# A change to a kernel

A Trainium2 kernel in raw Bass. Each change is traced through the code before it is run; then its result is given, and at the end why.

## The inputs

From the reference program:

~~~python
kernel_name = 'mk_xattn_ffn_d1_seqx_r8_b8fdf1'
~~~

The reference program's inputs, by name, type and shape:

~~~text
x: float32 [64, 64, 128]
ctx_1024: float32 [64, 64, 128]
L0_xattn_Wq: float32 [128, 128]
L0_xattn_bq: float32 [128]
L0_xattn_Wkv: float32 [256, 128]
L0_xattn_bkv: float32 [256]
L0_xattn_q_gamma: float32 [8]
L0_xattn_k_gamma: float32 [8]
L0_ffn_w1: float32 [128, 512]
L0_ffn_b1: float32 [512]
L0_ffn_w2: float32 [512, 128]
L0_ffn_b2: float32 [128]
~~~

## The kernel

This version passes the check below. Parts that the changes do not touch are left out, as marked.

~~~python
from contextlib import ExitStack
import numpy as np
import concourse.bass as bass
from concourse import mybir
F32 = mybir.dt.float32
F16 = mybir.dt.float16
I32 = mybir.dt.int32
ALU = mybir.AluOpType
ACT = mybir.ActivationFunctionType
AX = mybir.AxisListType
P = 128
BATCH, SEQ, DIM = 64, 64, 128
TOKENS = BATCH * SEQ
HEADS, DH = 16, 8
FF = 512
TILES = TOKENS // P
STEPS = TILES // 2
PAIRS = HEADS // 2
ROWS = 32
KT = HEADS * ROWS // P
SIDE = 2 * HEADS * ROWS
K_BASE = SIDE + ROWS
VW = 16
GT = 4
GROUPS = TILES // GT
GTOK = GT * P
CH = FF // P
UNITS = 2
UW = CH // UNITS * GTOK
SAFE_SCORE = 60.0
LOWEST_SHIFT = -60000.0
LN_EPS = 1e-5
RMS_EPS = 1.1920928955078125e-07
FIX = 256.0
ROUND = 12582912.0
SEG = 64
def xattn_ffn(nc, x_d, ctx_d, wq_d, bq_d, wkv_d, bkv_d, gq_d, gk_d, w1_d, b1_d, w2_d, b2_d, out_d):
# ... lines 38 to 41 left out
    w2_v = w2_d.rearrange("(c p) d -> p c d", p=P)
    def runs(n, count):
        return not isinstance(n, int) or 0 <= n < count
    ctx = ExitStack()
    with ctx:
        def sb(name, shape, dt=F32):
            return ctx.enter_context(nc.sbuf_tensor(name, shape, dt))
        def ps(name, shape, dt=F32):
            return ctx.enter_context(nc.psum_tensor(name, shape, dt))
# ... lines 51 to 59 left out
        wq_raw = sb("wq_raw", [P, DIM])
        wkv_raw = sb("wkv_raw", [P, 2, DIM])
        wqT = sb("wqT", [P, DIM])
        wqgT = sb("wqgT", [P, DIM])
        wkT = sb("wkT", [P, HEADS, DH])
        wvT = sb("wvT", [P, 2, 4, 2, DH])
        bkv_rep = sb("bkv_rep", [P, 2 * DIM])
        bv_rep = sb("bv_rep", [P, 4, 2, DH])
        gq_rep = sb("gq_rep", [P, DH])
        gk_rep = sb("gk_rep", [P, DH])
        gqk = sb("gqk", [P, DH])
        w1 = sb("w1", [P, FF])
        w2 = sb("w2", [P, CH, DIM])
        B_Q, B_QG, B_K, B_1, B_2, B_END = 0, DIM, 2 * DIM, 3 * DIM, 3 * DIM + FF, 4 * DIM + FF
        BR = 96
        b_q = sb("b_q", [BR, DIM])
        b_rows = sb("b_rows", [BR, B_END])
        b_rest = sb("b_rest", [BR, B_END])
        b_parts = sb("b_parts", [P, B_END], F16)
        x_all = sb("x_all", [P, TOKENS])
        c_in = [sb(f"c_in{k}", [P, 2, DIM]) for k in range(2)]
        stats = [sb(f"stats{k}", [P, 4, 3]) for k in range(2)]
        stats_guard = sb("stats_guard", [P, 6])
        moments = sb("moments", [P, 1, 2])
        var_eps = sb("var_eps", [P, 4])
        rstd = [sb(f"rstd{k}", [P, 4]) for k in range(2)]
        xn2_all = sb("xn2_all", [P, TOKENS])
        xn = sb("xn", [P, 2, DIM])
        xcT = sb("xcT", [P, 2, 2, P])
        qk_sq = sb("qk_sq", [P, 2, 2, DIM])
        ms = sb("ms", [P, 4 * HEADS])
        ms_ln = sb("ms_ln", [P, 4 * HEADS])
        rms_inv = sb("rms_inv", [P, 4 * HEADS])
        qk_hat = sb("qk_hat", [P, 2, 2, DIM])
        parts = [sb(f"parts{k}", [P, 2 * K_BASE + 32], F16) for k in range(2)]
        def side(buf, which):
            return parts[buf][:, K_BASE * which:K_BASE * which + SIDE]
        def slot(buf, which, n):
            return side(buf, which).rearrange("p (g s d) -> p g s d", s=4, d=DH)[:, :, n, :]
        def both(buf, offset, stride):
            return parts[buf][:, offset:offset + 2 * stride].rearrange("p (w r) -> p w r", w=2)[:, :, 0:SIDE].rearrange(
                "p w (g s d) -> p w g s d", s=4, d=DH)
        high_slots = [both(buf, 0, K_BASE + DH)[:, :, :, 0:2, :] for buf in range(2)]
        low_slot = [both(buf, 2 * DH, K_BASE - 2 * DH)[:, :, :, 0, :] for buf in range(2)]
        partsT = [sb(f"partsT{buf}", [P, 2, 2, KT, P], F16) for buf in range(2)]
        probs = [sb(f"probs{i}", [P, 2, 2, P]) for i in range(4)]
        v_blk = [sb(f"v_blk{k}", [P, 4, PAIRS, 2, VW]) for k in range(4)]
        outT = sb("outT", [P, 2, 2, P])
        den_inv = sb("den_inv", [P, 2 * HEADS])
        attn = sb("attn", [P, 2 * DIM])
        gqk_sq = sb("gqk_sq", [P, DH])
        bound_sq = sb("bound_sq", [P, 1])
        minus_max = sb("minus_max", [P, TILES * HEADS], F16)
        row_max = sb("row_max", [P, 4, KT])
        x_guard = sb("x_guard", [P, DIM])
        c_guard = sb("c_guard", [P, DIM])
        xn_guard = sb("xn_guard", [P, 1, DIM])
        x2T = [sb(f"x2T{k}", [P, GTOK]) for k in range(2)]
        hz = [sb(f"hz{u}", [P, UW]) for u in range(UNITS)]
        seg0 = [sb(f"seg0{u}", [P, UW]) for u in range(UNITS)]
        frac = [sb(f"frac{u}", [P, UW], I32) for u in range(UNITS)]
        g_lo = [sb(f"g_lo{k}", [P, UW]) for k in range(3)]
        y_raw = [sb(f"y_raw{u}", [P, UW]) for u in range(UNITS)]
        act_q = [sb(f"act_q{u}", [P, UW // GTOK, GTOK]) for u in range(UNITS)]
        banks_p = ps("banks_p", [P, 1536])
        bank_in = banks_p[:, 0:512]
        g_hi = banks_p[:, 512:1536]
        bank_qk = banks_p[:, 512:1024]
        bank_qkT = banks_p[:, 1024:1536].bitcast(F16)
        bank_o = ps("bank_o", [P, 512])
        banks_s = [ps(f"banks_s{t}", [P, 1024]) for t in range(2)]
        def bank_s(i):
            return banks_s[i // 2][:, 512 * (i % 2):512 * (i % 2 + 1)]
        names = """wqkv_loaded small_loaded ffw_loaded identity_set identity_ready consts_set consts_ready pick_set
            b_zeroed v_zeroed parts_zeroed blocks_set w_transposed wq_ready w_ready setup_dve gqk_ready bq_ready bqk_ready ffn_ready
            x_loaded c_loaded c_free ln_stats ln_var ln_rstd xn_centred xn_ready
            in_t in_t_copied qk_proj qk_squared ms_ready ms_logged rms_ready qk_normed
            hi_ready shift_ready lo_ready parts_t0 parts_t1 scores_ready probs_ready v_proj v_evac
            pv_done outT_copied out_back den_ready attn_ready x1_ready
            bound_sq_ready g_done g_loaded g_stats g_moments g_var g_rstd g_centred g_xn g_in_t g_in_copied
            g_qk g_squared g_ms g_logged g_rms g_normed  g_high g_parts_t g_parts_copied g_scores g_max
            ln2_stats xn2_ready x2_t x2_t_copied h_first hz_first h_proj hz_ready
            seg_ready frac_ready glo_ready ghi_ready rise_ready slope_done gelu0_done gelu1_done actq0_ready actq1_ready
            actq0_used ff_proj ffr_ready y_ready y_stored tail_sum tail_act tail_proj tail_rounded tail_ready""".split()
        S = {n: ctx.enter_context(nc.semaphore(n)) for n in names}
        def wait(eng, name, value):
            if not isinstance(value, int) or value > 0:
                eng.wait_ge(S[name], value)
        def wait_alone(eng, name, value):
            wait(eng, name, value)
            if not isinstance(value, int):
                eng.nop(nofuse=True)
        block = ctx.enter_context(nc.Block())
        SAFE_BITS = int(np.float32((SAFE_SCORE / DH) ** 2).view(np.int32))
        def guarded(eng, tile_stages):
            eng.wait_ge(S["bound_sq_ready"], 1)
            bits = eng.value_load(bound_sq[0:1, 0:1].bitcast(I32))
            with eng.If(bits > SAFE_BITS):
                with eng.Fori(0, TILES) as t:
                    tile_stages(t)
                eng.wait_ge(S["g_done"], TILES + 1)
        def tok(step_or_group, tile, tiles_per):
            return bass.ds((step_or_group * tiles_per + tile) * P, P)
        @block.sync
        def _(sp):
            def load_x(s):
                wait(sp, "x_loaded", s * 16)
                sp.dma_start(x_all[:, bass.ds(s * 2 * P, 2 * P)].rearrange("p (t d) -> p t d", t=2),
                             x_tok[:, bass.ds(s * 2, 2), :]).then_inc(S["x_loaded"], 16)
            def load_c(s, par):
                wait(sp, "c_loaded", s * 16)
                wait(sp, "c_free", s * 16 if not isinstance(s, int) or s > 1 else 0)
                sp.dma_start(c_in[par][:], c_tok[:, bass.ds(s * 2, 2), :]).then_inc(S["c_loaded"], 16)
# ... lines 173 to 186 left out
            def guard(t):
                sp.wait_ge(S["g_done"], t + 1)
                sp.dma_start(x_guard[:], x_tok[:, t, :]).then_inc(S["g_loaded"], 16)
                sp.dma_start(c_guard[:], c_tok[:, t, :]).then_inc(S["g_loaded"], 16)
            def turn_parts(s):
                sp.wait_ge(S["hi_ready"], s + 1)
                sp.wait_ge(S["shift_ready"], s + 1)
                sp.wait_ge(S["lo_ready"], s + 1)
                wait(sp, "scores_ready", 4 * (s - 1))
                for which in range(2):
                    sp.dma_start_transpose(partsT[s % 2][:, which, :, :, :].rearrange("p t k n -> p (t k) n"),
                                           side(s % 2, which)).then_inc(S[f"parts_t{s % 2}"], 16)
            guarded(sp, guard)
            for s in range(STEPS):
                if runs(s + 2, STEPS):
                    load_c(s + 2, s % 2)
                if runs(s + 4, STEPS):
                    load_x(s + 4)
                turn_parts(s)
            for g in range(0, GROUPS - 1):
                sp.wait_ge(S["y_ready"], g + 1)
                sp.dma_start(out_tok[:, bass.ds(g * GT, GT), :],
                             x_all[:, bass.ds(g * GTOK, GTOK)].rearrange("p (t d) -> p t d", t=GT)).then_inc(S["y_stored"], 16)
            t0 = TILES - GT
            sp.wait_ge(S["tail_ready"], 1)
            sp.dma_start(out_tok[:, t0:t0 + 2, :], x_all[:, P * t0:P * (t0 + 2)].rearrange("p (t d) -> p t d", t=2)).then_inc(S["y_stored"], 16)
            sp.wait_ge(S["tail_ready"], 2)
            sp.dma_start(out_tok[:, t0 + 2:t0 + 4, :], x_all[:, P * (t0 + 2):P * (t0 + 4)].rearrange("p (t d) -> p t d", t=2)).then_inc(S["y_stored"], 16)
            sp.wait_ge(S["y_stored"], 16 * (GROUPS + 1))
        @block.gpsimd
        def _(pool):
# ... lines 218 to 224 left out
            def centre(out, x, mean, n, done):
                return g.tensor_tensor(out, x.rearrange("p (t d) -> p t d", t=n), mean.to_broadcast([P, n, DIM]), ALU.subtract).then_inc(S[done], 1)
            def scale(out, by, n, done):
                return g.tensor_tensor(out, out, by.unsqueeze(2).to_broadcast([P, n, DIM]), ALU.mult).then_inc(S[done], 1)
            def norms(i):
                first, second = runs(i + 2, STEPS), runs(i - 4, STEPS)
                cols = slice(0 if first else 2, 4 if second else 2)
                st, rs = stats[i % 2], rstd[i % 2]
                if first:
                    wait(pool, "ln_stats", i + 3)
                    wait(pool, "in_t", i + 2)
                if second:
                    wait(pool, "ln2_stats", i - 3)
                wait(pool, "xn2_ready", 2 * (i - 5))
                wait(pool, "ln_rstd", i + 2)
                g.tensor_scalar(var_eps[:, cols], st[:, cols, 2], 1.0 / DIM, LN_EPS, ALU.mult, ALU.add).then_inc(S["ln_var"], 1)
                if first:
                    centre(xn[:], x_all[:, (i + 2) * 2 * P:(i + 3) * 2 * P], st[:, 0:2, 1:2], 2, "xn_centred")
                pool.wait_ge(S["ln_var"], i + 3)
                g.tensor_tensor(rs[:, cols], var_eps[:, cols], minus_half[:, cols], ALU.pow).then_inc(S["ln_rstd"], 1)
                if first:
                    pool.wait_ge(S["xn_centred"], i + 3)
                    pool.wait_ge(S["ln_rstd"], i + 3)
                    scale(xn[:], rs[:, 0:2], 2, "xn_ready")
            def lows(s):
                wait(pool, "hi_ready", s + 1)
                wait(pool, f"parts_t{s % 2}", 32 * (s // 2))
                g.tensor_tensor(low_slot[s % 2], qk_hat[:].rearrange("p w t (h d) -> p w (t h) d", d=DH), high_slots[s % 2][:, :, :, 0, :],
                                ALU.subtract).then_inc(S["lo_ready"], 1)
            def residual(s):
                wait(pool, "attn_ready", s + 1)
                xs = x_all[:, bass.ds(s * 2 * P, 2 * P)]
                g.tensor_tensor(xs, xs, attn[:], ALU.add).then_inc(S["x1_ready"], 1)
            def step(i):
                norms(i)
                if runs(i + 1, STEPS):
                    lows(i + 1)
                if runs(i - 2, STEPS):
                    residual(i - 2)
            g.tensor_copy(ident16[:], ident[:]).then_inc(S["consts_ready"], 1)
# ... lines 265 to 285 left out
            def guard(t):
                wait_alone(pool, "g_moments", t + 1)
                g.tensor_scalar(var_eps[:, 0:1], moments[:, :, 1], 1.0, LN_EPS, ALU.mult, ALU.add).then_inc(S["g_var"], 1)
                centre(xn_guard[:], x_guard[:], moments[:, :, 0:1], 1, "g_centred")
                pool.wait_ge(S["g_var"], t + 1)
                g.tensor_tensor(rstd[1][:, 0:1], var_eps[:, 0:1], minus_half[:, 0:1], ALU.pow).then_inc(S["g_rstd"], 1)
                pool.wait_ge(S["g_centred"], t + 1)
                pool.wait_ge(S["g_rstd"], t + 1)
                scale(xn_guard[:], rstd[1][:, 0:1], 1, "g_xn")
            guarded(pool, guard)
            step(-1)
# ... lines 297 to 306 left out
            def f_interpolate(gr, u):
                n = UNITS * gr + u
                wait(pool, "slope_done", n + 1)
                if gr + 1 < GROUPS:
                    wait(pool, "frac_ready", n + UNITS + 1)
                else:
                    wait(pool, "actq1_ready", gr)
                g.tensor_tensor(y_raw[u][:], g_lo[n % 3][:], y_raw[u][:], ALU.add).then_inc(S[f"gelu{u}_done"], 1)
# ... lines 315 to 323 left out
        def _(act):
            a = nc.scalar
            for dst, src in ((wq_raw[:], wq_d), (wkv_raw[:], wkv_v)):
                act.dma_start(dst, src).then_inc(S["wqkv_loaded"], 16)
            act.dma_start(b_q[:], bq_d.unsqueeze(0).to_broadcast([BR, DIM])).then_inc(S["small_loaded"], 16)
            a.preload_act_table_set("natural_log_exp_and_others")
            def copy_in(s):
                wait(act, "in_t", s + 1)
                wait(act, "v_proj", s)
                a.activation(xcT[:].rearrange("p a t n -> p (a t n)"), bank_in, ACT.Copy).then_inc(S["in_t_copied"], 1)
            def square(s):
                wait(act, "qk_proj", s + 1)
                wait(act, "ms_ready", s)
                a.activation(qk_sq[:].rearrange("p w t d -> p w (t d)"),
                             banks_p[:, 256:1280].rearrange("p (w r) -> p w r", w=2)[:, :, 0:2 * DIM], ACT.Square).then_inc(S["qk_squared"], 1)
            def rms(s):
                wait(act, "ms_ready", s + 1)
                a.activation(ms_ln[:], ms[:], ACT.Ln, bias=rms_eps[:], scale=1.0 / DH).then_inc(S["ms_logged"], 1)
                wait(act, "ms_logged", s + 1)
                wait(act, "qk_normed", s)
                a.activation(rms_inv[:], ms_ln[:], ACT.Exp, scale=-0.5).then_inc(S["rms_ready"], 1)
            def copy_outT(s):
                wait(act, "pv_done", s + 1)
                wait(act, "out_back", s)
                a.activation(outT[:].rearrange("p t g n -> p (t g n)"), bank_o[:], ACT.Copy).then_inc(S["outT_copied"], 1)
            def exps(s, i):
                wait(act, "scores_ready", 4 * s + i + 1)
                wait(act, "pv_done", s)
                a.activation(probs[i][:].rearrange("p t g n -> p (t g n)"), bank_s(i), ACT.Exp).then_inc(S["probs_ready"], 1)
            def step(s):
                if runs(s + 1, STEPS):
                    square(s + 1)
                    rms(s + 1)
                if runs(s - 2, STEPS):
                    copy_outT(s - 2)
                if runs(s + 2, STEPS):
                    copy_in(s + 2)
                if runs(s - 1, STEPS):
                    for i in range(4):
                        exps(s - 1, i)
            act.wait_ge(S["setup_dve"], 5)
            def guard(t):
                act.wait_ge(S["g_in_t"], t + 1)
                a.activation(xcT[:, :, 0, :], bank_in[:, 0:2 * P].rearrange("p (a n) -> p a n", a=2), ACT.Copy).then_inc(S["g_in_copied"], 1)
                act.wait_ge(S["g_qk"], t + 1)
                a.activation(qk_sq[:, 0, :, :],
                             banks_p[:, 256:1024].rearrange("p (w r) -> p w r", w=2)[:, :, 0:DIM], ACT.Square).then_inc(S["g_squared"], 1)
                act.wait_ge(S["g_ms"], t + 1)
                a.activation(ms_ln[:, 0:2 * HEADS], ms[:, 0:2 * HEADS], ACT.Ln, bias=rms_eps[:], scale=1.0 / DH).then_inc(S["g_logged"], 1)
                act.wait_ge(S["g_logged"], t + 1)
                a.activation(rms_inv[:, 0:2 * HEADS], ms_ln[:, 0:2 * HEADS], ACT.Exp, scale=-0.5).then_inc(S["g_rms"], 1)
                act.wait_ge(S["g_parts_t"], t + 1)
                a.activation(partsT[0][:, :, 0, :, :].rearrange("p w k n -> p w (k n)"), bank_qkT.rearrange("p (w r) -> p w r", w=2), ACT.Copy).then_inc(S["g_parts_copied"], 1)
            guarded(act, guard)
            for s in range(-2, STEPS - 1):
                step(s)
            def copy_x2(gr):
                wait(act, "x2_t", gr + 1)
                wait(act, "h_proj", UNITS * (gr - 1))
                a.activation(x2T[gr % 2][:], bank_in, ACT.Copy).then_inc(S["x2_t_copied"], 1)
            def round_hidden(gr, u):
                n = UNITS * gr + u
                wait(act, "h_proj", n + 1)
                wait(act, "frac_ready", n - 1)
                a.activation(hz[u][:], banks_s[u][:], ACT.Identity, bias=round_c[:]).then_inc(S["hz_ready"], 1)
            def gelu_low(gr, u):
                n = UNITS * gr + u
                wait(act, "seg_ready", n + 1)
                if n >= 3:
                    wait(act, f"gelu{(n - 3) % 2}_done", (n - 3) // 2 + 1)
                a.activation(g_lo[n % 3][:], seg0[u][:], ACT.Gelu, bias=gelu_lo[:], scale=1.0 / FIX).then_inc(S["glo_ready"], 1)
            def gelu_high(gr, u):
                n = UNITS * gr + u
                wait(act, "slope_done", n)
                if n == 0:
                    act.wait_ge(S["hz_first"], 1)
                a.activation(g_hi, seg0[u][:], ACT.Gelu, bias=gelu_hi[:], scale=1.0 / FIX).then_inc(S["ghi_ready"], 1)
            def round_out_ff(gr):
                wait(act, "ff_proj", gr + 1)
                a.activation(bank_o[:], bank_o[:], ACT.Identity, bias=round_out[:]).then_inc(S["ffr_ready"], 1)
            def unit(stage, n):
                if n < UNITS * GROUPS:
                    stage(n // UNITS, n % UNITS)
            def group(gr):
                n = UNITS * gr
                unit(gelu_high, n + 1)
                unit(gelu_low, n + 2)
                unit(round_hidden, n + 3)
                if gr >= 1:
                    round_out_ff(gr - 1)
                unit(gelu_high, n + 2)
                unit(gelu_low, n + 3)
                unit(round_hidden, n + 4)
                if gr + 3 < GROUPS:
                    copy_x2(gr + 3)
            last = STEPS - 1
            copy_x2(0)
            step(last)
            copy_x2(1)
            copy_outT(last - 1)
            for i in range(4):
                exps(last, i)
            a.preload_act_table(ACT.Gelu)
            gelu_low(0, 0)
            round_hidden(0, 1)
            gelu_high(0, 0)
            copy_outT(last)
            gelu_low(0, 1)
            round_hidden(1, 0)
            copy_x2(2)
            for gr in range(GROUPS):
                group(gr)
            for half in range(2):
                act.wait_ge(S["tail_proj"], half + 1)
                y = banks_s[0][:, GTOK * half:GTOK * half + 2 * DIM]
                a.activation(y, y, ACT.Identity, bias=round_out[:]).then_inc(S["tail_rounded"], 1)
        @block.vector
        def _(dve):
            v = nc.vector
            for dst, value in ((rms_eps, RMS_EPS), (round_c, ROUND), (round_out, ROUND / FIX),
                               (gelu_lo, -ROUND / FIX), (gelu_hi, (SEG - ROUND) / FIX)):
                v.memset(dst[:], value).then_inc(S["setup_dve"], 1)
            v.memset(b_parts[:], 0.0).then_inc(S["b_zeroed"], 1)
            v.memset(minus_max[:], 0.0).then_inc(S["g_done"], 1)
            def clear_v(k):
                v.memset(v_blk[k][:, :, :, :, :].rearrange("p b q h e -> p (b q h e)"), 0.0).then_inc(S["v_zeroed"], 1)
            def by_token(s):
                return x_all[:, bass.ds(s * 2 * P, 2 * P)].rearrange("p (t d) -> p d t", t=2)
            def ln_statistics(s):
                wait(dve, "x_loaded", (s + 1) * 16)
                wait(dve, "xn_ready", s - 1)
                v.bn_stats(stats[s % 2][:, 0:2, :].rearrange("p t e -> p (t e)"), by_token(s)).then_inc(S["ln_stats"], 1)
            def ln2_statistics(s):
                wait(dve, "x1_ready", s + 1)
                wait(dve, "xn2_ready", 2 * (s - 1))
                v.bn_stats(stats[s % 2][:, 2:4, :].rearrange("p t e -> p (t e)"), by_token(s)).then_inc(S["ln2_stats"], 1)
            def norm_x2(s):
                wait(dve, "ln_rstd", s + 7)
                for t in range(2):
                    v.tensor_scalar(xn2_all[:, tok(s, t, 2)], x_all[:, tok(s, t, 2)], stats[s % 2][:, 2 + t, 1:2], rstd[s % 2][:, 2 + t:3 + t],
                                    ALU.subtract, ALU.mult).then_inc(S["xn2_ready"], 1)
            def mean_square(s):
                wait(dve, "qk_squared", s + 1)
                wait(dve, "ms_logged", s)
                v.tensor_reduce(ms[:], qk_sq[:].rearrange("p w t (h d) -> p (w t h) d", d=DH), AX.X, ALU.add).then_inc(S["ms_ready"], 1)
            def normalise(s):
                wait(dve, "rms_ready", s + 1)
                wait(dve, "lo_ready", s)
                wait(dve, "hi_ready", s)
                v.tensor_tensor(qk_hat[:].rearrange("p w t (h d) -> p (w t h) d", d=DH),
                                bank_qk.rearrange("p (e d) -> p e d", d=DH),
                                rms_inv[:].unsqueeze(2).to_broadcast([P, 4 * HEADS, DH]), ALU.mult).then_inc(S["qk_normed"], 1)
            def highs(s):
                if isinstance(s, int) and s == 0:
                    dve.wait_ge(S["parts_zeroed"], 5)
                wait(dve, "qk_normed", s + 1)
                wait(dve, f"parts_t{s % 2}", 32 * (s // 2))
                hat = qk_hat[:].rearrange("p w t (h d) -> p w (t h) d", d=DH)
                v.tensor_copy(high_slots[s % 2], hat.unsqueeze(3).to_broadcast([P, 2, 2 * HEADS, 2, DH])).then_inc(S["hi_ready"], 1)
                v.tensor_copy(slot(s % 2, 0, 3)[:, :, 0].rearrange("p (t k i) -> p t k i", t=2, i=4),
                              minus_max[:, bass.ds(s * 2 * HEADS, 2 * HEADS)].rearrange("p (t i k) -> p t k i", t=2, i=4)).then_inc(S["shift_ready"], 1)
            def bias_v(s, par):
                wait(dve, "v_proj", s + 1)
                wait(dve, "pv_done", s - 3)
                if isinstance(s, int) and s == 2:
                    dve.wait_ge(S["blocks_set"], 8)
                for half in range(2):
                    rows = slice(64 * half, 64 * half + 64)
                    v.tensor_tensor(v_blk[par][rows, :, :, half, 0:DH],
                                    bank_in[rows, 0:4 * 64].rearrange("p (b q d) -> p b q d", b=4, d=DH),
                                    bv_rep[rows, :, :, :].rearrange("p i g d -> p (i g) d").unsqueeze(1).to_broadcast([64, 4, PAIRS, DH]),
                                    ALU.add).then_inc(S["v_evac"], 1)
            def heads_out(s):
                wait(dve, "out_back", s + 1)
                wait(dve, "x1_ready", s)
                o = bank_o[:].rearrange("p (c e) -> p c e", e=VW)
                v.reciprocal(den_inv[:], o[:, :, DH]).then_inc(S["den_ready"], 1)
                wait(dve, "den_ready", s + 1)
                v.tensor_tensor(attn[:].rearrange("p (c d) -> p c d", d=DH), o[:, :, 0:DH],
                                den_inv[:].unsqueeze(2).to_broadcast([P, 2 * HEADS, DH]), ALU.mult).then_inc(S["attn_ready"], 1)
            def step(s, par):
                if runs(s + 1, STEPS):
                    mean_square(s + 1)
                if runs(s - 3, STEPS):
                    ln2_statistics(s - 3)
                if runs(s + 1, STEPS):
                    bias_v(s + 1, (par + 1) % 4)
                    normalise(s + 1)
                    highs(s + 1)
                if runs(s - 2, STEPS):
                    heads_out(s - 2)
                if runs(s - 4, STEPS):
                    norm_x2(s - 4)
                if runs(s + 3, STEPS):
                    ln_statistics(s + 3)
            clear_v(0)
            step(-3, 1)
            clear_v(1)
            dve.wait_ge(S["w_transposed"], 1)
            for gg in range(2):
                v.tensor_copy(wqT[:].rearrange("p (g f i d) -> p g i f d", g=2, f=2, d=DH)[:, gg],
                              bank_qk[:, 64 * gg:64 * gg + 64].rearrange("p (i f d) -> p i f d", f=2, d=DH)).then_inc(S["wq_ready"], 1)
            for gg in range(2):
                kvT = bank_qk[:, DIM + DIM * gg:2 * DIM + DIM * gg].rearrange("p (h d e) -> p h d e", d=DH, e=2)
                for half in range(2):
                    v.tensor_copy(wkT[:, 8 * gg + 4 * half:8 * gg + 4 * half + 4, :], kvT[:, half::2, :, 0]).then_inc(S["w_ready"], 1)
                    v.tensor_copy(wvT[:, half, :, gg, :], kvT[:, half::2, :, 1]).then_inc(S["w_ready"], 1)
            done = 5
            def setup(instruction, then=True):
                nonlocal done
                instruction.then_inc(S["setup_dve"], 1)
                done += 1
                if then:
                    dve.wait_ge(S["setup_dve"], done)
            def bias_parts(cols, stage, ready):
                if stage == 0:
                    setup(v.tensor_copy(b_parts[0:BR, cols], b_rows[:, cols]))
                elif stage == 1:
                    setup(v.tensor_tensor(b_rest[0:64, cols], b_rows[0:64, cols], b_parts[0:64, cols], ALU.subtract))
                elif stage == 2:
                    setup(v.tensor_copy(b_parts[0:64, cols], b_rest[0:64, cols]))
                elif stage == 3:
                    setup(v.tensor_tensor(b_rest[0:32, cols], b_rest[0:32, cols], b_parts[0:32, cols], ALU.subtract))
                else:
                    v.tensor_copy(b_parts[0:32, cols], b_rest[0:32, cols]).then_inc(S[ready], 1)
            dve.wait_ge(S["small_loaded"], 16 * 4)
            dve.wait_ge(S["b_zeroed"], 1)
            kv = bkv_rep[:].rearrange("p (h d e) -> p h d e", d=DH, e=2)
            v.scalar_tensor_tensor(gqk[:], gq_rep[:], float(DH) ** -0.5, gk_rep[:], ALU.mult, ALU.mult).then_inc(S["gqk_ready"], 1)
            for gg in range(2):
                at = B_Q + 64 * gg
                v.tensor_copy(b_rows[:, at:at + 64].rearrange("p (f i d) -> p f i d", f=2, d=DH),
                              b_q[:, 64 * gg:64 * gg + 64].rearrange("p (i f d) -> p f i d", f=2, d=DH)).then_inc(S["bq_ready"], 1)
            dve.wait_ge(S["gqk_ready"], 1)
            setup(v.tensor_tensor(gqk_sq[:], gqk[:], gqk[:], ALU.mult), then=False)
            for gg in range(2):
                at = B_K + 64 * gg
# ... lines 561 to 565 left out
            setup(v.tensor_tensor(b_rows[:, B_QG:B_K].rearrange("p (h d) -> p h d", d=DH), b_rows[:, B_Q:B_QG].rearrange("p (h d) -> p h d", d=DH),
                                  gqk[0:BR, :].unsqueeze(1).to_broadcast([BR, HEADS, DH]), ALU.mult), then=False)
            dve.wait_ge(S["wq_ready"], 2)
            v.tensor_tensor(wqgT[:].rearrange("p (h d) -> p h d", d=DH), wqT[:].rearrange("p (h d) -> p h d", d=DH),
                            gqk[:].unsqueeze(1).to_broadcast([P, HEADS, DH]), ALU.mult).then_inc(S["w_ready"], 1)
            dve.wait_ge(S["setup_dve"], done)
            for stage in range(5):
# ... lines 573 to 577 left out
            def guard(t):
                dve.wait_ge(S["g_loaded"], 2 * 16 * t + 32)
                v.bn_stats(stats_guard[:], x_guard[:]).then_inc(S["g_stats"], 1)
                wait_alone(dve, "g_stats", t + 1)
                v.bn_aggr(moments[:, 0, :], stats_guard[:]).then_inc(S["g_moments"], 1)
# ... lines 583 to 586 left out
                v.tensor_tensor(hat, bank_qk[:, 0:2 * DIM].rearrange("p (e d) -> p e d", d=DH),
                                rms_inv[:, 0:2 * HEADS].unsqueeze(2).to_broadcast([P, 2 * HEADS, DH]), ALU.mult).then_inc(S["g_normed"], 1)
                dve.wait_ge(S["g_normed"], t + 1)
                for which in range(2):
# ... lines 591 to 597 left out
                v.tensor_scalar(minus_max[:, bass.ds(t * HEADS, HEADS)], row_max[:].rearrange("p i k -> p (i k)"),
                                -1.0, LOWEST_SHIFT, ALU.mult, ALU.max).then_inc(S["g_done"], 1)
            dve.wait_ge(S["xn_ready"], 1)
            dve.wait_ge(S["parts_zeroed"], 5)
            step(-2, 2)
            guarded(dve, guard)
            def scale_w1():
                dve.wait_ge(S["ffw_loaded"], 16 * 4)
                v.tensor_scalar(w1[:], w1[:], FIX, None, ALU.mult).then_inc(S["ffn_ready"], 1)
            ffn_bias = slice(B_1, B_END)
            scale_w1()
            setup(v.tensor_scalar(b_rows[:, B_1:B_2], b_rows[:, B_1:B_2], FIX, None, ALU.mult))
            bias_parts(ffn_bias, 0, "ffn_ready")
            bias_parts(ffn_bias, 1, "ffn_ready")
# ... lines 612 to 616 left out
            def residual(s):
                wait(dve, "attn_ready", s + 1)
                xs = x_all[:, s * 2 * P:(s + 1) * 2 * P]
                v.tensor_tensor(xs, xs, attn[:], ALU.add).then_inc(S["x1_ready"], 1)
            def round_first(c):
                dve.wait_ge(S[("h_first", "h_proj")[c]], 1)
                v.tensor_scalar(hz[0][:, GTOK * c:GTOK * (c + 1)], (bank_qk, bank_in)[c], ROUND, None,
                                ALU.add).then_inc(S[("hz_first", "hz_ready")[c]], 1)
            def f_segment(gr, u):
                n = UNITS * gr + u
                if n == 0:
                    dve.wait_ge(S["hz_first"], 1)
                wait(dve, "hz_ready", n + 1)
                wait(dve, "ghi_ready", n - 1)
                wait(dve, "glo_ready", n - 1)
                v.tensor_scalar(seg0[u][:].bitcast(I32), hz[u][:].bitcast(I32), -SEG, None, ALU.bitwise_and).then_inc(S["seg_ready"], 1)
            def f_fraction(gr, u):
                n = UNITS * gr + u
                wait(dve, "slope_done", n - 1)
                v.tensor_scalar(frac[u][:], hz[u][:].bitcast(I32), SEG - 1, None, ALU.bitwise_and).then_inc(S["frac_ready"], 1)
            def f_rise(gr, u):
                n = UNITS * gr + u
                wait(dve, "ghi_ready", n + 1)
                wait(dve, "glo_ready", n + 1)
                v.tensor_tensor(g_hi, g_hi, g_lo[n % 3][:], ALU.subtract).then_inc(S["rise_ready"], 1)
            def f_slope(gr, u):
                n = UNITS * gr + u
                wait(dve, "rise_ready", n + 1)
                wait(dve, "frac_ready", n + 1)
                wait(dve, f"actq{u}_ready", gr)
                v.scalar_tensor_tensor(y_raw[u][:], g_hi, 1.0 / SEG, frac[u][:], ALU.mult, ALU.mult).then_inc(S["slope_done"], 1)
            def f_round(gr, u):
                wait(dve, f"gelu{u}_done", gr + 1)
                wait(dve, ("actq0_used", "ff_proj")[u], gr)
                v.tensor_scalar(act_q[u][:].rearrange("p c n -> p (c n)"), y_raw[u][:], ROUND / FIX, ROUND / FIX, ALU.add, ALU.subtract).then_inc(S[f"actq{u}_ready"], 1)
            def f_out(gr):
                wait(dve, "ffr_ready", gr + 1)
                xs = x_all[:, gr * GTOK:(gr + 1) * GTOK]
                v.scalar_tensor_tensor(xs, bank_o[:], ROUND / FIX, xs, ALU.subtract, ALU.add).then_inc(S["y_ready"], 1)
            def group(gr):
                f_rise(gr, 0)
                f_slope(gr, 0)
                if gr >= 1:
                    f_round(gr - 1, 1)
                if gr + 1 < GROUPS:
                    f_segment(gr + 1, 0)
                    f_fraction(gr + 1, 0)
                if gr == 1:
                    norm_x2(STEPS - 1)
                f_rise(gr, 1)
                f_slope(gr, 1)
                if gr == 0:
                    heads_out(STEPS - 1)
                    residual(STEPS - 1)
                    ln2_statistics(STEPS - 1)
                if 1 <= gr < GROUPS - 1:
                    f_out(gr - 1)
                f_round(gr, 0)
                if gr + 1 < GROUPS:
                    f_segment(gr + 1, 1)
                    f_fraction(gr + 1, 1)
            ln2_statistics(STEPS - 3)
            norm_x2(STEPS - 4)
            round_first(0)
            heads_out(STEPS - 2)
            residual(STEPS - 2)
            round_first(1)
            f_segment(0, 0)
            f_fraction(0, 0)
            ln2_statistics(STEPS - 2)
            f_segment(0, 1)
            f_fraction(0, 1)
            norm_x2(STEPS - 3)
            norm_x2(STEPS - 2)
            for gr in range(GROUPS):
                group(gr)
            last = GROUPS - 1
            lo = g_lo[(UNITS * GROUPS - 1) % 3]
            dve.wait_ge(S["slope_done"], UNITS * GROUPS)
            dve.wait_ge(S["ff_proj"], last)
            for c in range(2):
                cols = slice(GTOK * c, GTOK * c + GTOK)
                v.tensor_tensor(y_raw[1][:, cols], lo[:, cols], y_raw[1][:, cols], ALU.add).then_inc(S["tail_sum"], 1)
            for c in range(2):
                dve.wait_ge(S["tail_sum"], c + 1)
                v.tensor_scalar(act_q[1][:, c, :], y_raw[1][:, GTOK * c:GTOK * c + GTOK], ROUND / FIX, ROUND / FIX,
                                ALU.add, ALU.subtract).then_inc(S["tail_act"], 1)
            f_out(last - 1)
            for half in range(2):
                dve.wait_ge(S["tail_rounded"], half + 1)
                xs = x_all[:, last * GTOK + 2 * DIM * half:last * GTOK + 2 * DIM * half + 2 * DIM]
                v.scalar_tensor_tensor(xs, banks_s[0][:, GTOK * half:GTOK * half + 2 * DIM], ROUND / FIX, xs,
                                       ALU.subtract, ALU.add).then_inc(S["tail_ready"], 1)
        @block.tensor
        def _(pe):
            t_ = nc.tensor
            pe.wait_ge(S["wqkv_loaded"], 16 * 2)
            pe.wait_ge(S["identity_ready"], 1)
            t_.transpose(bank_qk[:, 0:DIM], wq_raw[:], ident[:])
            for c in range(2):
                last = t_.transpose(bank_qk[:, DIM * (c + 1):DIM * (c + 2)], wkv_raw[:, c, :], ident[:])
            last.then_inc(S["w_transposed"], 1)
            def bias(bank, b0, width, times):
                t_.matmul(bank.rearrange("p (t d) -> p t d", t=times), pick16[:],
                          b_parts[:, b0:b0 + width].unsqueeze(1).to_broadcast([P, times, width]), start=True, stop=False)
            def transpose_in(s, par):
                wait(pe, "c_loaded", (s + 1) * 16)
                wait(pe, "v_evac", 2 * s)
                wait(pe, "qk_squared", s)
                for t in range(2):
                    last = t_.transpose(bank_in[:, P * (2 + t):P * (3 + t)], c_in[par][:, t, :], ident[:])
                last.then_inc(S["c_free"], 32 if isinstance(s, int) and s == 0 else 16)
                wait(pe, "xn_ready", s + 1)
                for t in range(2):
                    last = t_.transpose(bank_in[:, P * t:P * t + P], xn[:, t, :], ident[:])
                last.then_inc(S["in_t"], 1)
            def project_qk(s):
# ... lines 734 to 738 left out
                wait(pe, "in_t_copied", s + 1)
                bias(bank_in[:, 2 * DIM:4 * DIM], B_Q, DIM, 2)
                for t in range(2):
                    t_.matmul(bank_in[:, DIM * (2 + t):DIM * (3 + t)], xcT[:, 0, t, :], wqT[:], start=False, stop=(t == 1))
# ... lines 743 to 747 left out
            def project_v(s):
                wait(pe, "in_t_copied", s + 1)
                wait(pe, "qk_squared", s + 1)
                for b in range(4):
                    for half in range(2):
                        w = wvT[:, half, :, :, :].rearrange("p i g d -> p (i g d)")
                        last = t_.matmul(bank_in[64 * half:64 * half + 64, 64 * b:64 * b + 64],
                                         xcT[:, 1, b // 2, 64 * (b % 2):64 * (b % 2) + 64], w, start=True, stop=True)
                last.then_inc(S["v_proj"], 1)
# ... lines 757 to 786 left out
            def out_back(s):
                wait(pe, "outT_copied", s + 1)
                for a in range(4):
                    last = t_.transpose(bank_o[:, P * a:P * a + P], outT[:, a // 2, a % 2, :], ident[:])
                last.then_inc(S["out_back"], 1)
            def step(s, par):
                if runs(s - 2, STEPS):
                    times_v(s - 2, 0, (par + 2) % 4)
                if runs(s + 1, STEPS):
                    project_v(s + 1)
                if runs(s - 2, STEPS):
                    times_v(s - 2, 1, (par + 2) % 4)
                if runs(s - 1, STEPS):
                    scores(s - 1, 0)
                if runs(s + 2, STEPS):
                    transpose_in(s + 2, par % 2)
                if runs(s - 1, STEPS):
                    scores(s - 1, 1)
                if runs(s - 2, STEPS):
                    out_back(s - 2)
                if runs(s + 2, STEPS):
                    project_qk(s + 2)
            def weights_ready():
                pe.wait_ge(S["wq_ready"], 2)
                pe.wait_ge(S["w_ready"], 9)
                pe.wait_ge(S["bqk_ready"], 1)
# ... lines 813 to 815 left out
            def guard(t):
# ... lines 817 to 819 left out
                weights_ready()
                bias(bank_qk[:, 0:2 * DIM], B_QG, 2 * DIM, 1)
                pe.wait_ge(S["g_in_copied"], t + 1)
                bias(bank_in[:, 2 * DIM:3 * DIM], B_Q, DIM, 1)
                t_.matmul(bank_in[:, 2 * DIM:3 * DIM], xcT[:, 0, 0, :], wqT[:], start=False, stop=True)
                t_.matmul(bank_qk[:, 0:DIM], xcT[:, 0, 0, :], wqgT[:], start=False, stop=False)
# ... lines 826 to 848 left out
            def transpose_x2(gr):
                wait(pe, "xn2_ready", GT * (gr + 1))
                wait(pe, "x2_t_copied", gr)
                for t in range(GT):
                    last = t_.transpose(bank_in[:, P * t:P * t + P], xn2_all[:, (GT * gr + t) * P:(GT * gr + t + 1) * P], ident[:])
                last.then_inc(S["x2_t"], 1)
            ones_row = pick16[:, 0:1].to_broadcast([P, GTOK])
            def hidden(gr, u):
                n = UNITS * gr + u
                wait(pe, "x2_t_copied", gr + 1)
                wait(pe, "hz_ready", n - 1)
                for c in range(CH // UNITS):
                    f0 = P * (CH // UNITS * u + c)
                    out = banks_s[u][:, GTOK * c:GTOK * (c + 1)]
                    t_.matmul(out, b_parts[:, B_1 + f0:B_1 + f0 + P], ones_row[:], start=True, stop=False)
                    last = t_.matmul(out, w1[:, f0:f0 + P], x2T[gr % 2][:], start=False, stop=True)
                last.then_inc(S["h_proj"], 1)
            def down(gr, u):
                if u == 0:
# ... lines 868 to 871 left out
                if u == 0:
                    bias(bank_o[:], B_2, DIM, GT)
                for t in range(GT):
                    out = bank_o[:, DIM * t:DIM * t + DIM]
# ... lines 876 to 879 left out
            def group(gr):
                if gr >= 1:
                    down(gr - 1, 1)
                if gr + 2 < GROUPS:
                    hidden(gr + 2, 0)
                if gr + 3 < GROUPS:
                    transpose_x2(gr + 3)
                down(gr, 0)
                if gr + 2 < GROUPS:
                    hidden(gr + 2, 1)
            def hidden_first(c):
                out = (bank_qk, bank_in)[c]
                t_.matmul(out, b_parts[:, B_1 + P * c:B_1 + P * c + P], ones_row[:], start=True, stop=False)
                t_.matmul(out, w1[:, P * c:P * c + P], x2T[0][:], start=False, stop=True).then_inc(S[("h_first", "h_proj")[c]], 1)
            last_step = STEPS - 1
            pe.wait_ge(S["v_evac"], 2 * STEPS)
# ... lines 896 to 905 left out
            out_back(last_step - 1)
            pe.wait_ge(S["x2_t_copied"], 2)
            hidden_first(1)
            pe.wait_ge(S["probs_ready"], 4 * STEPS)
# ... lines 910 to 913 left out
            out_back(last_step)
            pe.wait_ge(S["hz_ready"], 1)
            transpose_x2(2)
            hidden(1, 1)
# ... lines 918 to 920 left out
            last = GROUPS - 1
            pe.wait_ge(S["hz_ready"], UNITS * GROUPS)
            for half in range(2):
                bias(banks_s[0][:, GTOK * half:GTOK * half + 2 * DIM], B_2, DIM, 2)
            def out_tile(t):
                c0 = GTOK * (t // 2) + DIM * (t % 2)
                return banks_s[0][:, c0:c0 + DIM]
# ... lines 928 to 938 left out
_INS = ['x', 'ctx_1024', 'L0_xattn_Wq', 'L0_xattn_bq', 'L0_xattn_Wkv', 'L0_xattn_bkv', 'L0_xattn_q_gamma',
        'L0_xattn_k_gamma', 'L0_ffn_w1', 'L0_ffn_b1', 'L0_ffn_w2', 'L0_ffn_b2']
_OUTS = [((BATCH, SEQ, DIM), 'float32')]
def kernel(**inputs):
# ... lines 943 to 948 left out
    for name in _INS:
        a = _np.ascontiguousarray(inputs[name])
        arrays[f"in_{name}_dram"] = a
        args.append(nc.dram_tensor(f"in_{name}_dram", a.shape, _mybir.dt.from_np(a.dtype), kind="ExternalInput").ap())
    for i, (shape, dtype) in enumerate(_OUTS):
        dt = _mybir.dt.from_np(_np.dtype(dtype))
        args.append(nc.dram_tensor(f"out_{i}_dram", shape, dt, kind="ExternalOutput").ap())
# ... lines 956 to 959 left out
~~~

## The check

Each version is built for the chip and then run in the instruction-level simulator with its race detector on. The run must end, and the outputs must be finite and agree with the reference within bounds. A version can fail by a data race, a semaphore race, a deadlock, NaN or inf, wrong values, a read of memory that it has not written, or a refusal by the build. The simulator fills memory that was never written with NaN and refuses most reads of bytes that still belong to an earlier tile.

## Change 1, to the kernel above

~~~diff
--- before.py
+++ after.py
@@ -83,6 +83,7 @@
         moments = sb("moments", [P, 1, 2])
         var_eps = sb("var_eps", [P, 4])
         rstd = [sb(f"rstd{k}", [P, 4]) for k in range(2)]
+        offset2 = [sb(f"offset2{k}", [P, 2]) for k in range(2)]
         xn2_all = sb("xn2_all", [P, TOKENS])
         xn = sb("xn", [P, 2, DIM])
         xcT = sb("xcT", [P, 2, 2, P])
@@ -138,7 +139,7 @@
             pv_done outT_copied out_back den_ready attn_ready x1_ready
             bound_sq_ready g_done g_loaded g_stats g_moments g_var g_rstd g_centred g_xn g_in_t g_in_copied
             g_qk g_squared g_ms g_logged g_rms g_normed  g_high g_parts_t g_parts_copied g_scores g_max
-            ln2_stats xn2_ready x2_t x2_t_copied h_first hz_first h_proj hz_ready
+            ln2_stats ln2_offset xn2_ready x2_t x2_t_copied h_first hz_first h_proj hz_ready
             seg_ready frac_ready glo_ready ghi_ready rise_ready slope_done gelu0_done gelu1_done actq0_ready actq1_ready
             actq0_used ff_proj ffr_ready y_ready y_stored tail_sum tail_act tail_proj tail_rounded tail_ready""".split()
         S = {n: ctx.enter_context(nc.semaphore(n)) for n in names}
@@ -350,6 +351,11 @@
                 wait(act, "scores_ready", 4 * s + i + 1)
                 wait(act, "pv_done", s)
                 a.activation(probs[i][:].rearrange("p t g n -> p (t g n)"), bank_s(i), ACT.Exp).then_inc(S["probs_ready"], 1)
+            def norm_x2(s):
+                wait(act, "ln2_offset", s + 1)
+                for t in range(2):
+                    a.activation(xn2_all[:, tok(s, t, 2)], x_all[:, tok(s, t, 2)], ACT.Identity, bias=offset2[s % 2][:, t:t + 1],
+                                 scale=rstd[s % 2][:, 2 + t:3 + t]).then_inc(S["xn2_ready"], 1)
             def step(s):
                 if runs(s + 1, STEPS):
                     square(s + 1)
@@ -358,6 +364,8 @@
                     copy_outT(s - 2)
                 if runs(s + 2, STEPS):
                     copy_in(s + 2)
+                if runs(s - 4, STEPS):
+                    norm_x2(s - 4)
                 if runs(s - 1, STEPS):
                     for i in range(4):
                         exps(s - 1, i)
@@ -428,11 +436,14 @@
             round_hidden(0, 1)
             gelu_high(0, 0)
             copy_outT(last)
+            norm_x2(STEPS - 3)
             gelu_low(0, 1)
             round_hidden(1, 0)
             copy_x2(2)
             for gr in range(GROUPS):
                 group(gr)
+                if gr < 2:
+                    norm_x2(STEPS - 2 + gr)
             for half in range(2):
                 act.wait_ge(S["tail_proj"], half + 1)
                 y = banks_s[0][:, GTOK * half:GTOK * half + 2 * DIM]
@@ -455,13 +466,13 @@
                 v.bn_stats(stats[s % 2][:, 0:2, :].rearrange("p t e -> p (t e)"), by_token(s)).then_inc(S["ln_stats"], 1)
             def ln2_statistics(s):
                 wait(dve, "x1_ready", s + 1)
+                wait(dve, "ln2_offset", s - 1)
+                v.bn_stats(stats[s % 2][:, 2:4, :].rearrange("p t e -> p (t e)"), by_token(s)).then_inc(S["ln2_stats"], 1)
+            def offset_x2(s):
+                wait(dve, "ln_rstd", s + 7)
                 wait(dve, "xn2_ready", 2 * (s - 1))
-                v.bn_stats(stats[s % 2][:, 2:4, :].rearrange("p t e -> p (t e)"), by_token(s)).then_inc(S["ln2_stats"], 1)
-            def norm_x2(s):
-                wait(dve, "ln_rstd", s + 7)
-                for t in range(2):
-                    v.tensor_scalar(xn2_all[:, tok(s, t, 2)], x_all[:, tok(s, t, 2)], stats[s % 2][:, 2 + t, 1:2], rstd[s % 2][:, 2 + t:3 + t],
-                                    ALU.subtract, ALU.mult).then_inc(S["xn2_ready"], 1)
+                v.scalar_tensor_tensor(offset2[s % 2][:], stats[s % 2][:, 2:4, 1], -1.0, rstd[s % 2][:, 2:4],
+                                       ALU.mult, ALU.mult).then_inc(S["ln2_offset"], 1)
             def mean_square(s):
                 wait(dve, "qk_squared", s + 1)
                 wait(dve, "ms_logged", s)
@@ -510,10 +521,10 @@
                     bias_v(s + 1, (par + 1) % 4)
                     normalise(s + 1)
                     highs(s + 1)
+                if runs(s - 4, STEPS):
+                    offset_x2(s - 4)
                 if runs(s - 2, STEPS):
                     heads_out(s - 2)
-                if runs(s - 4, STEPS):
-                    norm_x2(s - 4)
                 if runs(s + 3, STEPS):
                     ln_statistics(s + 3)
             clear_v(0)
@@ -662,7 +673,7 @@
                     f_segment(gr + 1, 0)
                     f_fraction(gr + 1, 0)
                 if gr == 1:
-                    norm_x2(STEPS - 1)
+                    offset_x2(STEPS - 1)
                 f_rise(gr, 1)
                 f_slope(gr, 1)
                 if gr == 0:
@@ -676,7 +687,7 @@
                     f_segment(gr + 1, 1)
                     f_fraction(gr + 1, 1)
             ln2_statistics(STEPS - 3)
-            norm_x2(STEPS - 4)
+            offset_x2(STEPS - 4)
             round_first(0)
             heads_out(STEPS - 2)
             residual(STEPS - 2)
@@ -686,8 +697,8 @@
             ln2_statistics(STEPS - 2)
             f_segment(0, 1)
             f_fraction(0, 1)
-            norm_x2(STEPS - 3)
-            norm_x2(STEPS - 2)
+            offset_x2(STEPS - 3)
+            offset_x2(STEPS - 2)
             for gr in range(GROUPS):
                 group(gr)
             last = GROUPS - 1
~~~

### Trace

1. The diff in order.
- Adds `offset2[0..1]`, [P, 2] fp32 in SBUF, 16 bytes per partition in all.
- Adds the semaphore `ln2_offset`.
- ACT gets `norm_x2(s)`: waits `ln2_offset`, reads `x_all`, `offset2[s % 2]`, `rstd[s % 2]`, writes `xn2_all`, increments `xn2_ready` twice.
- ACT `step(s)` calls `norm_x2(s - 4)` between `copy_in` and `exps`.
- ACT tail calls `norm_x2(STEPS - 3)` after `copy_outT(last)`, then `norm_x2(STEPS - 2 + gr)` after groups 0 and 1.
- DVE `ln2_statistics` now waits `ln2_offset` at s-1 instead of `xn2_ready`.
- DVE `norm_x2` becomes `offset_x2`: waits `ln_rstd` s+7 and `xn2_ready` 2(s-1), writes `offset2`.
- DVE `step` calls `offset_x2(s - 4)` before `heads_out`. The tail calls become `offset_x2` for STEPS-4, -3, -2 and, in group 1, STEPS-1.

2. Operands. `scalar_tensor_tensor(offset2..., stats[:, 2:4, 1], -1.0, rstd[:, 2:4], mult, mult)` has [P, 2] shapes on all sides, all in SBUF from partition 0, and gives -mean·rstd. ACT computes `func(scale * in + bias)` with scale and bias as [P, 1] operands, as the Trainium skill's "ScalarE: Activation LUTs" states, so x·rstd - mean·rstd is the same formula. Legal and algebraically right.

3. Who orders `rstd` and `x_all` for ACT? `wait(act, "ln2_offset", s + 1)` follows `offset_x2(s)`, which waited `ln_rstd` s+7, the increment of pool `norms(s + 4)`. That `norms` waited `ln2_stats` s+1, and `ln2_statistics(s)` waited `x1_ready` s+1. The chain covers the residual, the statistics and rstd.

4. Can `rstd` be overwritten early? Pool `norms(i)` waits `xn2_ready` 2(i-5), meant to mean that `norm_x2(i-6)` is finished. For i = 10 that is 10, steps 0..4, and rstd[0] was last used by step 4. `offset2[s % 2]` waits 2(s-1): for s = 6 that is 10, step 4 finished. Both hold while ACT runs every step in order.

5. Can `stats` be overwritten early? `ln2_statistics(s)` waits `ln2_offset` s-1, so `offset_x2(s-2)` has read it. The pool's read in `norms(s+2)` ended before `ln_rstd` s+5, which that same offset waited for. This closes the removed `xn2_ready` wait.

6. Does the steady loop cycle? In step 8, DVE `offset_x2(4)` needs `ln_rstd` 11 from pool `norms(8)`. Its needs are `ln_stats` 11 (DVE step 7), `in_t` 10 (PE step 7), `ln2_stats` 5 (earlier in DVE step 8) and `xn2_ready` 6 (ACT through step 2). ACT `norm_x2(4)` then waits on DVE items that need `rms(9)`, already issued earlier in ACT's step 8, and `project_v(9)`, whose probs come from ACT step 7. No cycle on the printed lines; the inside of `times_v` and `scores` is left out.

7. Does f_out overwrite `x_all` under ACT's read? `f_out(gr)` waits `ffr_ready` gr+1, which follows `down(gr)`, `hidden(gr)`, the x2T copy and `transpose_x2(gr)`, waiting `xn2_ready` 4(gr+1). With all steps normalised that orders the read before the write.

8. Now list ACT's calls with real numbers. `TILES` = 32, `STEPS` = 16, `GROUPS` = 8. `for s in range(-2, STEPS - 1)` runs s = -2..14, and `step(last)` runs s = 15. `if runs(s - 4, STEPS): norm_x2(s - 4)` therefore covers steps 0..11. The tail has `norm_x2(STEPS - 3)` = 13, then 14 after `group(0)` and 15 after `group(1)`. Is step 12 anywhere? From `step(last)` the printed tail goes `copy_x2(1)`, `copy_outT(last - 1)`, `exps(last, i)`, the preload, `gelu_low(0, 0)`, `round_hidden(0, 1)`, `gelu_high(0, 0)`, `copy_outT(last)`, `norm_x2(STEPS - 3)`. There is no call for 12, and nothing in this tail is left out. DVE does have `offset_x2(STEPS - 4)`, which only produces the offset; its former `norm_x2(STEPS - 4)` was the writer of those columns and is gone.

9. Follow the counts. After step 11 `xn2_ready` = 24. `offset_x2(13)` waits 24: met. ACT `norm_x2(13)` waits `ln2_offset` 14: met, count becomes 26. `offset_x2(14)` waits 26, met by step 13 where step 12 was meant; it overwrites offset2[0] that nobody read. Pool `norms(18)` waits 26 and also proceeds. `norm_x2(14)` runs after ACT's `group(0)`, giving 28. `norms(19)` and `offset_x2(15)` wait 28, so `norm_x2(15)` gives 30. The run does not stop here.

10. Does anything hang before the missing data is read? ACT `group(0)` needs DVE's group 0 and h_proj up to 5, from steps already transposed. DVE blocks in group 1 at `offset_x2(15)` only until ACT's `norm_x2(14)`, and ACT's group 0 needs nothing beyond DVE's group 0. Group 0's `ln2_statistics(15)` waits `ln2_offset` 14, met. So the pipeline advances.

11. The consumer. PE group 3 calls `transpose_x2(6)`: `wait(pe, "xn2_ready", GT * (gr + 1))` is 28, which is met. It transposes tiles 24..27, columns 3072..3583 of `xn2_all`. Tiles 24 and 25 are step 12, columns 3072..3327. `xn2_all` has no other printed writer; the guard uses `xn_guard`. These bytes were never written and hold NaN in the simulator.

12. Later, PE group 4 calls `transpose_x2(7)`, waiting for 32. The total is 2 · 15 = 30, so that wait would never be met. This is also certain, but one group after the unwritten read.

13. Weighing. Every newly added dependency is sound in the steady state. The fault is the tail's missing `norm_x2(12)`, certain on every schedule. It is first met as PE's read of unwritten `xn2_all` columns in `transpose_x2(6)`; if the run were allowed past that NaN, it would hang at `xn2_ready` 32. The forecast is a read of never-written memory, with the deadlock as the nearest alternative.

Verdict before the run: it reads memory that it has not written, or goes out of bounds (chance of passing: 2 in 100).

### Result

The version produced NaN or inf.

~~~text
NonfiniteError: banks_p has 32768 nan elements, 50%
~~~

## Trying a fix

Step 8 found the missing `norm_x2(12)`, step 11 the reader. The message fits both: tiles 24 and 25, transposed into `bank_in` of `banks_p`, give 2 · 128 · 128 = 32768 elements, half of its 128 · 512. ACT's tail needs one `norm_x2(STEPS - 4)`, before step 13's.

~~~diff
--- before.py
+++ after.py
@@ -432,4 +432,5 @@
             for i in range(4):
                 exps(last, i)
+            norm_x2(STEPS - 4)
             a.preload_act_table(ACT.Gelu)
             gelu_low(0, 0)
~~~

Steps 0 to 15 now each run once, in order, so `xn2_ready` ends at 32 and 24, 26, 28 mean the intended steps. A deadlock is the new risk, but `gelu_low(0, 0)` already needs `f_segment(0, 0)`, which follows `offset_x2(12)` on DVE, so the earlier wait asks for nothing new. `Identity` already runs in the loop. A hidden fault in the later groups or in the values remains possible, but less likely. Chance of passing: 88 in 100.

The patched version passed the check.

The run confirms the cause: step 12's call alone ends the NaN, and the run finishes (the patched version was not run on a chip). The patch cures the fault and keeps every step's normalisation on ACT. `a.preload_act_table(ACT.Gelu)` now stands behind the wait for `ln2_offset` 13. Beside `norm_x2(STEPS - 3)`, the call would leave the preload free; no run tested that place.

## Why change 1 failed

The rule that decides the case comes from the code: a semaphore count does not say which step raised it. `transpose_x2(6)` waits for `GT * (gr + 1)` increments, and step 14's two stood in for the two that step 12 owed. The simulator's NaN fill then showed the gap. The reader that tripped is likely `copy_x2(6)`, which takes the whole of `bank_in`; the message names the tensor but no instruction.

Before the change, DVE's `norm_x2(STEPS - 4)` stood ahead of the calls for later steps, so program order made each count mean its step. A chip would be harmed too (not run): it would use stale SBUF bytes, and by the code `transpose_x2(7)` would then wait without end.

The trace in hindsight. Step 8 reached the cause, and step 11 followed it to the right columns. The outcome was named imprecisely: step 13 has it "first met as PE's read of unwritten `xn2_all` columns", but the check let that read pass and reported the NaN in `banks_p`.

Step 6 is false in "`ln2_stats` 5 (earlier in DVE step 8)": the fifth increment is `ln2_statistics(4)`, issued in DVE step 7, as 7 - 3 = 4. Step 10's "only until ACT's `norm_x2(14)`" omits `ln_rstd` 22, which `norms(19)` raises after that same count of 28. Step 10's "ACT's group 0 needs nothing beyond DVE's group 0" also omits `gelu0_done` 1, which `gelu_low(1, 1)` waits for; Pool raises it in `f_interpolate(0, 0)`, and the place of that call against `norms(19)` is in left-out lines. In step 6, "whose probs" does not fit `project_v(9)`, which reads `xcT` and `wvT`; it fits `times_v(6, 0)`, issued ahead of it on PE. None of these alters the finding.

The result settles that the run reaches the NaN before any hang. Step 12's hang is sound but was not run; the patched version has 32 increments and lacks it. Step 6 left `times_v` and `scores` unseen.

To carry over. When a per-step writer moves to another engine, list its calls step by step in the steady loop and the tail, and compare both the set of steps and the total with the largest count waited for. A counting semaphore lets later steps stand in for a missing one.
